# A change to a kernel

A Trainium2 kernel in raw Bass. Each change is traced through the code before it is run; then its result is given, and at the end why.

## The inputs

The reference program's inputs, by name, type and shape:

~~~text
L0_attn_a_x: float32 [4, 2048, 256]
L0_attn_a_W: float32 [256, 256]
L0_attn_a_b: float32 [256]
L0_attn_b_Wq: float32 [1024, 256]
L0_attn_b_bq: float32 [1024]
L0_attn_b_Wk: float32 [1024, 256]
L0_attn_b_bk: float32 [1024]
L0_attn_b_Wv: float32 [1024, 256]
L0_attn_b_bv: float32 [1024]
L0_attn_b_Wo: float32 [256, 1024]
L0_attn_b_bo: float32 [256]
L0_ffn_W_r: float32 [256, 256]
L0_ffn_W_k: float32 [256, 256]
L0_ffn_W_v: float32 [256, 256]
L0_ffn_mu_r: float32 [256]
L0_ffn_mu_k: float32 [256]
~~~

## The kernel

This version passes the check below. Parts that the changes do not touch are left out, as marked.

~~~python
from contextlib import ExitStack
import concourse.bass as bass
import numpy as np
from concourse import mybir
# ... lines 5 to 10 stand in the diff
P = 128
BATCH, SEQ, C = 4, 2048, 256
NBLK = BATCH * SEQ // P
BPB = SEQ // P
CK = C // P
EPS = 1e-5
HEADS, HD = 16, 64
QKV = HEADS * HD
# ... lines 19 to 26 stand in the diff
    def __call__(self, sem, count):
        if not isinstance(count, int) or count > 0:
            self.eng.wait_ge(sem, count)
def identity(nc, pool, tile, made, n=1):
    nc.gpsimd.memset(tile[:, :], 0.0).then_inc(made, 1)
    pool.wait_ge(made, n)
    nc.gpsimd.affine_select(out=tile[:, :], in_=tile[:, :], compare_op=ALU.not_equal, fill=1.0,
                            base=0, pattern=[[-1, P]], channel_multiplier=1).then_inc(made, 1)
def ffn_constants(nc, stack):
    def sb(what, shape, dt=F32):
        return stack.enter_context(nc.sbuf_tensor(f"ffn_{what}", shape, dt))
    return (sb("w_h", [P, 3, CK, C], F32R), sb("w_l", [P, 3, CK, C], F32R), sb("mu", [P, 2, CK]), sb("ident", [P, P]))
def ffn_phase(nc, sems, name, x_in, x_out, tiles, weights=None, value=None):
# ... lines 40 to 47 left out
    def sem(what):
        return sems.enter_context(nc.semaphore(f"{name}_{what}"))
    with ExitStack() as mem:
        def sb(what, shape, dt=F32):
            return mem.enter_context(nc.sbuf_tensor(f"{name}_{what}", shape, dt))
        def bank(what):
            return mem.enter_context(nc.psum_tensor(f"{name}_{what}", [P, 2, 512], F32))
        x_raw = sb("x_raw", [P, 2, CB, C])
        x = sb("x", [P, SLOTS, CB, C])
        x_new = sb("x_new", [P, 2, CB, C])
        xn = sb("xn", [P, CB, C])
# ... lines 59 to 64 left out
        carrier = sb("carrier", [P, 1])
# ... lines 66 to 75 left out
        gate = sb("gate", [P, 2, 2 * C])
        gated = sb("gated", [P, 2, 2 * C])
        if weights is not None:
            w_raw = sb("w_raw", [P, 3, CK, C])
        w_h, w_l, mu, ident = tiles
# ... lines 81 to 89 left out
        w_high = sem("w_high")
        w_low = sem("w_low")
# ... lines 92 to 112 left out
        x_made = sem("x_made")
        if value is not None:
            value_wt, value_b = value
            wa = sb("wa", [P, CK, C])
            ba = sb("ba", [P, C])
            vb = sb("vb", [P, BATCH, C])
# ... lines 119 to 128 left out
            value_now = sb("value_now", [P, C])
            value_now_made = sem("value_now_made")
        def chunk(ap, c):
            return ap[:, bass.ts(c, CB), :]
# ... lines 133 to 145 left out
        def _(sp):
            need = Need(sp)
            if value is not None:
# ... lines 149 to 159 left out
            def batch(sp, b):
                for s in range(CPB):
                    c = b * CPB + s
                    if before(b, s):
                        sp.wait_ge(x_made, c)
# ... lines 165 to 169 left out
            sp.wait_ge(x_made, CHUNKS)
# ... lines 171 to 174 left out
        def _(pool):
# ... lines 176 to 179 left out
            if weights is not None:
                identity(nc, pool, ident, ident_made, 3)
            pool.wait_ge(ident_made, 2)
            def inverse_std(n, made):
                nc.gpsimd.tensor_tensor(veps[:, :], mv[:, :, 1], eps[:, :], ALU.add).then_inc(veps_made, 1)
                pool.wait_ge(veps_made, n)
                nc.gpsimd.tensor_tensor(rstd[:, :], veps[:, :], power[:, :], ALU.pow).then_inc(made, 1)
            first = 1 if value is not None else 0
            if value is not None:
                pool.wait_ge(va_mv, 1)
                inverse_std(1, va_rstd)
            def next_value(b):
                if value is not None:
                    nc.gpsimd.tensor_copy(value_now[:, :], vb[:, b, :]).then_inc(value_now_made, 1)
            def take(b, slot, loads):
                if value is None:
                    return
                pool.wait_ge(load[slot % 2], 16 * loads)
                pool.wait_ge(value_now_made, b + 1)
                row = value_now[:, :].unsqueeze(1).broadcast_to([P, CB, C])
                nc.gpsimd.tensor_tensor(x[:, slot, :, :], x_raw[:, slot % 2, :, :], row,
                                        ALU.add).then_inc(valued, 1)
# ... lines 202 to 205 left out
            def step_of(c, s):
                pool.wait_ge(xt_made, c + 1)
                need(mix_made, 2 * c)
                for k in range(CK):
                    nc.gpsimd.tensor_tensor(step[:, k, :], xt[:, s % 2, k, 1:N + 1], xt[:, s % 2, k, 0:N],
                                            ALU.subtract).then_inc(step_made, 1)
            if value is not None:
# ... lines 213 to 220 left out
            def add_gated(c, s):
                need(stored[s % 2], 16 * (c // 2) if isinstance(c, int) else 8 * (c - s % 2))
                for h in range(2):
                    pool.wait_ge(gated_made, 2 * c + h + 1)
                    flat = lambda tile: tile.rearrange("p (h a) c -> p h (a c)", h=2)[:, h]
                    last = nc.gpsimd.tensor_tensor(flat(x_new[:, s % 2, :, :]), flat(x[:, s % SLOTS, :, :]),
                                                   gated[:, h, :], ALU.add)
                last.then_inc(x_made, 1)
            def batch(pool, b):
                for s in range(CPB):
# ... lines 231 to 235 left out
                    if remain(b, s, 3) and s == 1 and value is not None:
# ... lines 237 to 239 left out
                    if remain(b, s, 3):
                        ahead = b + (s + 3) // CPB
                        if s == 1 and value is not None:
                            next_value(ahead)
                        if value is not None:
                            need(x_made, c)
# ... lines 246 to 249 left out
        def _(dve):
            need = Need(dve)
            def moments(src, n, made):
                for j in range(CB):
                    last = nc.vector.bn_stats(stats[:, j, :], src[:, j, :])
                last.then_inc(stats_made, 1)
                dve.wait_ge(stats_made, n)
                nc.vector.memset(carrier[:, :], 0.0)
# ... lines 258 to 260 left out
            def normalize(src, made):
                for j in range(CB):
                    last = nc.vector.tensor_scalar(xn[:, j, :], src[:, j, :], mv[:, j, 0:1], rstd[:, j:j + 1],
                                                   ALU.subtract, ALU.mult)
                last.then_inc(made, 1)
            first = 1 if value is not None else 0
            if value is not None:
# ... lines 268 to 271 left out
            if weights is not None:
                dve.wait_ge(consts, 16 * 5)
                dve.wait_ge(w_high, 1)
                nc.vector.tensor_tensor(w_l[:, :, :, :], w_raw[:, :, :, :], w_h[:, :, :, :].bitcast(F32),
                                        ALU.subtract).then_inc(w_low, 1)
            if value is not None:
                for b in range(BATCH):
                    dve.wait_ge(va_done, b + 1)
                    nc.vector.tensor_tensor(vb[:, b, :], (k_ps, v_ps)[b // 2][:, b % 2, 0:C],
                                            ba[:, :], ALU.add).then_inc(vb_made, 1)
            def moments_of(c, slot):
# ... lines 283 to 285 left out
                moments(x[:, slot, :, :], c + 1 + first, mv_made)
            def normalize_of(c, slot):
                dve.wait_ge(rstd_made, c + 1)
                need(t_done, c)
                if value is not None:
                    dve.wait_ge(va_t, BATCH)
                normalize(x[:, slot, :, :], xn_made)
            def mix_of(c, s):
                need(mixh_made, 2 * c)
                need(mixl_made, 2 * c)
                for k in range(CK):
                    dve.wait_ge(step_made, CK * c + k + 1)
                    for m in (K, R):
                        last = nc.vector.scalar_tensor_tensor(
                            mix[:, m, k, :], step[:, k, :], mu[:, m, k:k + 1], xt[:, s % 2, k, 0:N],
                            ALU.mult, ALU.add)
                        if k == CK - 1:
                            last.then_inc(mix_made, 1)
            def mix_low(c, n):
# ... lines 305 to 307 left out
                nc.vector.tensor_tensor(mix_l[:, m, :, :], mix[:, m, :, :], mix_h[:, m, :, :].bitcast(F32),
                                        ALU.subtract).then_inc(mixl_made, 1)
# ... lines 310 to 316 left out
            def act_low(c):
                for m in range(CK):
                    dve.wait_ge(acth_made, CK * c + m + 1)
                    need(v_done, 2 * c)
                    nc.vector.tensor_tensor(act_l[:, m, :], act[:, m, :], act_h[:, m, :].bitcast(F32),
                                            ALU.subtract).then_inc(actl_made, 1)
            def gate_value(c):
                need(x_made, c)
                for h in range(2):
                    dve.wait_ge(gate_made, 2 * c + h + 1)
                    dve.wait_ge(v_done, 2 * c + h + 1)
                    nc.vector.tensor_tensor(gated[:, h, :], v_ps[:, h, :], gate[:, h, :],
                                            ALU.mult).then_inc(gated_made, 1)
# ... lines 330 to 348 left out
        def _(act_e):
            need = Need(act_e)
            if value is not None:
                act_e.dma_start(wa[:, :, :], value_wt.rearrange("(k p) c -> p k c", p=P)).then_inc(wa_in, 16)
                act_e.dma_start(ba[:, :], value_b.partition_broadcast(P)).then_inc(wa_in, 16)
            if weights is not None:
# ... lines 355 to 360 left out
                nc.scalar.activation(w_h[:, :, :, :], w_raw[:, :, :, :], ACT.Copy).then_inc(w_high, 1)
            if value is not None:
                act_e.wait_ge(va_t, BATCH)
                for b in range(BATCH):
                    nc.scalar.activation(mix[:, b // 2, :, (b % 2) * P:(b % 2 + 1) * P],
                                         t_ps[:, :, b * P:(b + 1) * P], ACT.Copy).then_inc(va_xt, 1)
            def transposed(c, s):
# ... lines 368 to 375 left out
                nc.scalar.activation(xt[:, s % 2, :, 0:1], before, ACT.Copy)
                nc.scalar.activation(xt[:, s % 2, :, 1:N + 1], t_ps[:, :, :], ACT.Copy).then_inc(xt_made, 1)
            def mix_high(c, n):
# ... lines 379 to 381 left out
                nc.scalar.activation(mix_h[:, m, :, :], mix[:, m, :, :], ACT.Copy).then_inc(mixh_made, 1)
            def act_high(c, m):
                act_e.wait_ge(act_made, CK * c + m + 1)
                need(v_done, 2 * c)
                nc.scalar.activation(act_h[:, m, :], act[:, m, :], ACT.Copy).then_inc(acth_made, 1)
            def take(slot, loads):
                act_e.wait_ge(load[slot % 2], 16 * loads)
                nc.scalar.activation(x[:, slot, :, :], x_raw[:, slot % 2, :, :], ACT.Copy).then_inc(valued, 1)
            if value is None:
# ... lines 391 to 396 left out
            def batch(act_e, b):
                for s in range(CPB):
# ... lines 399 to 420 left out
                    if value is None and remain(b, s, 3):
                        ahead = b + (s + 3) // CPB
                        need(x_made, c)
# ... lines 424 to 426 left out
        def _(pe):
            need = Need(pe)
            w_parts = (w_h, w_l)
            if weights is not None:
                pe.wait_ge(ident_made, 4)
            if value is not None:
# ... lines 433 to 440 left out
                for b in range(BATCH):
                    for k in range(CK):
                        last = nc.tensor.matmul((k_ps, v_ps)[b // 2][:, b % 2, 0:C],
# ... lines 444 to 455 left out
            if weights is not None:
                pe.wait_ge(w_low, 1)
            def values(c):
                pe.wait_ge(actl_made, CK * (c + 1))
                for h in range(2):
                    need(gated_made, 2 * (c - 1) + h + 1)
                    if value is not None and isinstance(c, int) and c == 0:
                        pe.wait_ge(vb_made, BATCH)
                    for j in range(2):
                        t = (2 * h + j) * P
                        for n, (wp, xp) in enumerate(TERMS):
                            for k in range(CK):
                                last = nc.tensor.matmul(
                                    v_ps[:, h, j * C:(j + 1) * C],
# ... lines 470 to 472 left out
            def batch(pe, b):
                for s in range(CPB):
# ... lines 475 to 490 left out
                    for h in range(2):
                        need(gate_made, 2 * (c - 1) + h + 1)
                        for j in range(2):
                            t = (2 * h + j) * P
                            for n, (wp, xp) in enumerate(TERMS):
                                for k in range(CK):
                                    last = nc.tensor.matmul(
                                        r_ps[:, h, j * C:(j + 1) * C],
# ... lines 499 to 503 left out
def attention_phase(nc, sems, x_in, x_out, wq_t, wk_t, wv, wo_t, bq, bk, bv, bo, cos, sin, sin_neg):
    AHEAD = 2
    WCOLS = 8
    VE = HD + 1
    HI, LO = 0, 1
    TERMS = ((HI, HI), (HI, LO), (LO, HI))
    QC, KC, VC = 0, QKV, 2 * QKV
    def sem(what):
        return sems.enter_context(nc.semaphore(f"at_{what}"))
    with ExitStack() as mem:
        def sb(what, shape, dt=F32):
# ... lines 515 to 524 stand in the diff
        nsin_sb = sb("nsin", [P, BPB, HD // 2])
        bias = sb("bias", [P, 2 * QKV])
        bv_cols = sb("bv_cols", [P, WCOLS])
        out_bias = sb("out_bias", [P, C])
# ... lines 529 to 534 stand in the diff
        x_ln = sb("x_ln", [P, 2, C])
        x_res = sb("x_res", [P, 2, C])
        stats = sb("stats", [P, 6])
        mv = sb("mv", [P, 2])
        veps = sb("veps", [P, 1])
        power = sb("power", [P, 1])
        eps = sb("eps", [P, 1])
        carrier = sb("carrier", [P, 2])
# ... lines 543 to 550 stand in the diff
        k_rope = sb("k_rope", [P, 2, 512])
        q_rope = sb("q_rope", [P, 2, 512])
        qt_h = sb("qt_h", [P, WCOLS, P], F32R)
        qt_l = sb("qt_l", [P, WCOLS, P], F32R)
        kt_h = sb("kt_h", [P, WCOLS, 2, P], F32R)
        kt_l = sb("kt_l", [P, WCOLS, 2, P], F32R)
        v_h = sb("v_h", [P, 2, HEADS, VE], F16)
# ... lines 558 to 572 stand in the diff
        tb = [pb(f"tb{n}", [P, 512]) for n in range(3)]
        tab_in = sem("tab_in")
        raw_in = [sem("raw_in0"), sem("raw_in1")]
        made = sem("made")
# ... lines 577 to 582 stand in the diff
        wo_scaled = sem("wo_scaled")
        bv_made = sem("bv_made")
        ob_done = sem("ob_done")
        out_bias_made = sem("out_bias_made")
        res_biased = sem("res_biased")
        wt_done = sem("wt_done")
        wt_high = sem("wt_high")
        wt_low = sem("wt_low")
# ... lines 591 to 614 left out
        kt_low = sem("kt_low")
        qt_high = sem("qt_high")
        qt_low = sem("qt_low")
        vp_done = sem("vp_done")
        v_high = sem("v_high")
# ... lines 620 to 626 stand in the diff
        pt_low = sem("pt_low")
        pv_done = sem("pv_done")
        inv_made = sem("inv_made")
        ctx_made = sem("ctx_made")
        tc_done = sem("tc_done")
# ... lines 632 to 634 left out
        x_made = sem("x_made")
# ... lines 636 to 638 left out
        LOW = {"pt": pt_low, "tc": ct_low, "tk": kt_low, "tq": qt_low, "tx": xt_low}
# ... lines 640 to 644 left out
        def low_count(what, i, n):
            return {"pt": 2 * NG * i + n + 1, "tc": 2 * (i - 1) + n + 1, "tk": 2 * (i + 1) + n + 1,
# ... lines 647 to 649 left out
        def wait_turn(pe, what, n, i):
            at = TURNS.index((what, n)) - 3
            step = i
            while True:
                if at < 0:
                    at, step = at + len(TURNS), step - 1
                if isinstance(step, int) and step < 0:
                    pe.wait_ge(qt_low, 2)
# ... lines 658 to 677 left out
        def _(sp):
# ... lines 679 to 681 left out
            def weights(n, ap):
                need(w_free, n - 1)
                sp.dma_start(raw[:, n % 2, :].rearrange("p (a b) -> p a b", a=ap.shape[0] // P),
                             ap.rearrange("(k p) c -> p k c", p=P)).then_inc(raw_in[n % 2], 16)
            weights(0, wk_t)
            weights(1, wq_t)
            tables = [(cos_sb[:, :, :], cos), (sin_sb[:, :, :], sin), (nsin_sb[:, :, :], sin_neg),
                      (bv_cols[:, :], bv), (out_bias[:, :], bo.partition_broadcast(P)),
                      (bias[:, 0:QKV], bq.partition_broadcast(P)), (bias[:, QKV:], bk.partition_broadcast(P))]
            for dst, src in tables:
                sp.dma_start(dst, src).then_inc(tab_in, 16)
            weights(2, wv)
            weights(3, wo_t)
            def pair(sp, j):
                for s in range(2):
# ... lines 697 to 701 left out
                    sp.dma_start(x_res[:, s, :], x_in[:, i, :]).then_inc(res_in[s], 16)
                    if exists(j, s - 1):
                        sp.wait_ge(x_made, i)
                        sp.dma_start(x_out[:, i - 1, :], x_res[:, 1 - s, :]).then_inc(stored[1 - s], 16)
            over_pairs(pair)(sp)
            sp.wait_ge(x_made, NBLK)
            sp.dma_start(x_out[:, NBLK - 1, :], x_res[:, 1, :]).then_inc(stored[1], 16)
# ... lines 709 to 711 left out
        def _(pool):
            need = Need(pool)
            def inverse_std(t):
                pool.wait_ge(mv_made, t + 1)
                need(xn_made, t)
                nc.gpsimd.tensor_tensor(veps[:, :], mv[:, 1:2], eps[:, :], ALU.add).then_inc(veps_made, 1)
# ... lines 718 to 721 left out
            nc.gpsimd.memset(masks[:, :, :], 0.0).then_inc(made, 1)
            identity(nc, pool, ident, made, 2)
            inverse_std(0)
            past = dict(compare_op=ALU.is_ge, fill=MASKED, base=0, pattern=[[1, P]], channel_multiplier=-1)
            own = dict(compare_op=ALU.is_ge, fill=MASKED, base=0, pattern=[[-1, P]], channel_multiplier=1)
            nc.gpsimd.memset(masks[:, 0, P:2 * P], MASKED).then_inc(made, 1)
            for m, half, kind in ((0, 0, own), (1, 0, own), (1, 1, past), (2, 0, past), (2, 1, own)):
                part = masks[:, m, half * P:(half + 1) * P]
                nc.gpsimd.affine_select(out=part, in_=part, **kind).then_inc(made, 1)
            nc.gpsimd.memset(kt_h[:, :, 1, :].bitcast(F32), 0.0).then_inc(made, 1)
# ... lines 732 to 736 left out
            nc.gpsimd.tensor_copy(mask_even[:, :], masks[:, 0, :]).then_inc(made, 1)
            def rope(f, ch, n, kind):
                biased_by, by, rope_sb, roped, transposed = kind
                is_q = int(rope_sb is q_rope)
                nth = 4 * f + 2 * is_q + ch + 1
                if not is_q:
                    pool.wait_ge(k_copied, 2 * f + ch + 1)
                    nc.gpsimd.tensor_tensor(proj[:, ch, :], proj[:, ch, :],
                                            bias[:, QKV + ch * 512:QKV + ch * 512 + 512], ALU.add).then_inc(k_biased, 1)
                pool.wait_ge(biased_by, 2 * f + ch + 1)
                nc.gpsimd.tensor_tensor(pool_carrier[:, :], eps[:, :], eps[:, :], ALU.add)
                part = lambda tile: tile[:, ch, :].rearrange("p (h d) -> p h d", d=HD // 2)
                nc.gpsimd.tensor_tensor(part(by_cos), part(proj), cos_sb[:, n, :].unsqueeze(1).broadcast_to(
                    [P, 16, HD // 2]), ALU.mult).then_inc(cos_made, 1)
                pool.wait_ge(cos_made, nth)
                pool.wait_ge(by, 2 * f + ch + 1)
                need(transposed, 2 * (f - 1) + ch + 1)
                nc.gpsimd.tensor_tensor(rope_sb[:, ch, :], by_cos[:, ch, :], by_sin[:, ch, :],
# ... lines 755 to 768 stand in the diff
                    if exists(j, s + 2):
                        inverse_std(i + 2)
                    pool.wait_ge(res_in[s], count(j, s))
                    pool.wait_ge(out_bias_made, 1)
                    nc.gpsimd.tensor_tensor(x_res[:, s, :], x_res[:, s, :], out_bias[:, :],
                                            ALU.add).then_inc(res_biased, 1)
                    if exists(j, s + 1):
                        for ch in range(2):
                            rope(i + 1, ch, (i + 1) % BPB, queries)
                    if exists(j, s + 2):
                        for ch in range(2):
                            rope(i + 2, ch, (i + 2) % BPB, keys)
            over_pairs(pair)(pool)
        @block.vector
        def _(dve):
            need = Need(dve)
            def moments(t, slot, loaded):
                dve.wait_ge(ln_in[slot], loaded)
                nc.vector.bn_stats(stats[:, :], x_ln[:, slot, :]).then_inc(stats_made, 1)
                dve.wait_ge(stats_made, t + 1)
                need(rstd_made, t)
                nc.vector.memset(carrier[:, 0:1], 0.0)
                nc.vector.bn_aggr(mv[:, :], stats[:, :]).then_inc(mv_made, 1)
            def normalize(t, slot):
                dve.wait_ge(rstd_made, t + 1)
# ... lines 794 to 801 stand in the diff
                low(xt_l[:, slot, :, :], bank[:, 0:C].rearrange("p (k t) -> p k t", k=CK),
                    xt_h[:, slot, :, :], xt_low)
            def sines(f, ch, n, biased, by):
                dve.wait_ge(biased, 2 * f + ch + 1)
                halves = proj[:, ch, :].rearrange("p (h e d) -> p e h d", e=2, d=HD // 2)
                out = by_sin[:, ch, :].rearrange("p (h e d) -> p e h d", e=2, d=HD // 2)
                for e, table in enumerate((nsin_sb, sin_sb)):
                    t = table[:, n, :].unsqueeze(1).broadcast_to([P, 8, HD // 2])
                    last = nc.vector.tensor_tensor(out[:, e], halves[:, 1 - e], t, ALU.mult)
# ... lines 811 to 815 left out
            def query_bias(f, ch):
                if isinstance(f, int) and f == 0:
                    dve.wait_ge(tab_in, 16 * 7)
                dve.wait_ge(q_done, 2 * f + ch + 1)
                dve.wait_ge(k_roped, 2 * f + ch + 1)
                nc.vector.tensor_tensor(proj[:, ch, :], pr_ps[:, ch, :], bias[:, ch * 512:ch * 512 + 512],
                                        ALU.add).then_inc(q_biased, 1)
# ... lines 823 to 852 stand in the diff
            dve.wait_ge(raw_in[0], 32)
            wv_raw = raw[:, 0, :].rearrange("p (a c) -> p a c", a=WCOLS)
            nc.vector.tensor_reduce(wsum[:, :], wv_raw, AX.X, ALU.add,
                                    apply_absolute_value=True).then_inc(v_chain, 1)
            dve.wait_ge(v_chain, 1)
            nc.vector.tensor_scalar(v_down[:, :], wsum[:, :], float(np.sqrt(C)) / V_TOP, 1e-30, ALU.mult,
                                    ALU.max).then_inc(v_chain, 1)
            dve.wait_ge(v_chain, 2)
            nc.vector.reciprocal(v_up[:, :], v_down[:, :]).then_inc(v_chain, 1)
            key_sines(0, 1, 0)
            dve.wait_ge(v_chain, 3)
            for a in range(WCOLS):
                last = nc.vector.tensor_scalar(wv_raw[:, a, :], wv_raw[:, a, :], v_up[:, a:a + 1], None, ALU.mult)
# ... lines 866 to 871 left out
            nc.vector.tensor_copy(bv_wide[:, :, :], bv_cols[:, :].unsqueeze(2).broadcast_to([P, WCOLS, P]))\
# ... lines 873 to 878 left out
            nc.vector.tensor_tensor(out_bias[:, :], c_ps[:, 0:C], out_bias[:, :], ALU.add).then_inc(out_bias_made, 1)
            qt_low_of(0, 1, tb[0])
            for n in range(2, 4):
                wv_low(n)
            wo_raw = raw[:, 1, :].rearrange("p (a c) -> p a c", a=WCOLS)
# ... lines 884 to 889 stand in the diff
                need(p_made, NG * bi + g - 1)
                nc.vector.memset(carrier[:, 1:2], 0.0)
# ... lines 892 to 913 stand in the diff
                    front, ahead = exists(j, s + 1), exists(j, s + 2)
                    def context(bi, g):
                        dve.wait_ge(pv_done, NG * bi + g + 1)
                        src = c_ps[:, 0:GROUP * VE].rearrange("p (h d) -> p h d", d=VE)
                        nc.vector.reciprocal(inv[:, :, :], src[:, :, HD:VE]).then_inc(inv_made, 1)
                        dve.wait_ge(inv_made, NG * bi + g + 1)
                        nc.vector.tensor_tensor(
                            ctx[:, g * GROUP * HD:(g + 1) * GROUP * HD].rearrange("p (h d) -> p h d", d=HD),
                            src[:, :, 0:HD], inv[:, :, :].broadcast_to([P, GROUP, HD]),
                            ALU.mult).then_inc(ctx_made, 1)
                    def pt_low_of(g):
                        for half in range(2):
# ... lines 926 to 932 stand in the diff
                    if front:
                        key_sines(i + 1, 1, (i + 1) % BPB)
                    if exists(j, s - 1):
                        context(i - 1, NG - 1)
                    for ch in range(2):
                        dve.wait_ge(v_high, 2 * i + ch + 1)
                        nc.vector.tensor_tensor(v_l[:, s, 8 * ch:8 * ch + 8, :],
                                                pr_ps[:, ch, :].rearrange("p (h d) -> p h d", d=HD),
                                                v_h[:, s, 8 * ch:8 * ch + 8, 0:HD], ALU.subtract).then_inc(v_low, 1)
# ... lines 942 to 953 left out
                        query_sines(i + 1, 0, (i + 1) % BPB)
                    tops(i, s, 3)
                    pt_low_of(1)
                    if ahead:
                        xt_low_of(i + 2, s, turn_bank("tx", 0))
# ... lines 959 to 966 stand in the diff
                        query_bias(i + 1, 1)
                        query_sines(i + 1, 1, (i + 1) % BPB)
                    context(i, 1)
                    pt_low_of(2)
                    if front:
                        if s == 1:
                            sel = ((j + 1) % (BPB // 2) + BPB // 2 - 1) // (BPB // 2)
                            nc.vector.tensor_copy(mask_even[:, :], masks[:, sel, :]).then_inc(mask_made, 1)
# ... lines 975 to 983 left out
            dve.wait_ge(pv_done, NG * NBLK)
            src = c_ps[:, 0:GROUP * VE].rearrange("p (h d) -> p h d", d=VE)
            nc.vector.reciprocal(inv[:, :, :], src[:, :, HD:VE]).then_inc(inv_made, 1)
            dve.wait_ge(inv_made, NG * NBLK)
            nc.vector.tensor_tensor(ctx[:, 3 * GROUP * HD:QKV].rearrange("p (h d) -> p h d", d=HD),
                                    src[:, :, 0:HD], inv[:, :, :].broadcast_to([P, GROUP, HD]),
                                    ALU.mult).then_inc(ctx_made, 1)
            for b in range(2):
# ... lines 992 to 998 stand in the diff
                nc.scalar.activation(out, in_, ACT.Copy).then_inc(sem_, 1)
            def xt_high_of(t, slot, bank):
                act.wait_ge(tx_done, t + 1)
                copy(xt_h[:, slot, :, :], bank[:, 0:C].rearrange("p (k t) -> p k t", k=CK), xt_high)
            def kt_high_of(f, b, slot, bank):
                act.wait_ge(tk_done, 2 * f + b + 1)
                copy(kt_h[:, 4 * b:4 * b + 4, slot, :], bank[:, :].rearrange("p (k t) -> p k t", k=4), kt_high)
            def qt_high_of(f, b, bank):
                act.wait_ge(tq_done, 2 * f + b + 1)
                copy(qt_h[:, 4 * b:4 * b + 4, :], bank[:, :].rearrange("p (k t) -> p k t", k=4), qt_high)
            def keys_copy(f, ch):
                act.wait_ge(k_done, 2 * f + ch + 1)
                Need(act)(q_roped, 2 * (f - 1) + ch + 1)
# ... lines 1012 to 1018 stand in the diff
                copy(w_h[:, k, VC + half * 512:VC + half * 512 + 512], s_ps[:, n % 2, :], wt_high)
            weights_high(0, KC)
            xt_high_of(0, 0, tb[0])
            weights_high(1, QC)
            xt_high_of(1, 1, tb[1])
# ... lines 1024 to 1026 left out
                kt_high_of(0, b, 0, tb[b])
            for n in range(2):
                wv_high(n)
            for b in range(2):
                qt_high_of(0, b, tb[(b + 2) % 3])
# ... lines 1032 to 1048 stand in the diff
                    front, ahead = exists(j, s + 1), exists(j, s + 2)
                    def pt_high_of(g):
                        for half in range(2):
                            n = 2 * g + half
                            act.wait_ge(pt_done, 2 * NG * i + n + 1)
                            copy(pt_h[:, g % 2, half, :], turn_bank("pt", n)[:, :], pt_high)
                    exps(i, 1)
                    for ch in range(2):
                        act.wait_ge(vp_done, 2 * i + ch + 1)
                        Need(act)(pv_done, NG * i if exists(j, s - 1) else 0)
                        copy(v_h[:, s, 8 * ch:8 * ch + 8, 0:HD],
                             pr_ps[:, ch, :].rearrange("p (h d) -> p h d", d=HD), v_high)
                    pt_high_of(0)
                    if exists(j, s - 1):
                        for b in range(2):
                            act.wait_ge(tc_done, 2 * (i - 1) + b + 1)
                            copy(ct_h[:, 4 * b:4 * b + 4, :],
# ... lines 1066 to 1086 left out
            for b in range(2):
                act.wait_ge(tc_done, 2 * (NBLK - 1) + b + 1)
                copy(ct_h[:, 4 * b:4 * b + 4, :], turn_bank("tc", b)[:, :].rearrange("p (k t) -> p k t", k=4),
                     ct_high)
        @block.tensor
        def _(pe):
            need = Need(pe)
            w = (w_h, w_l)
            wo = (wo_h, wo_l)
            xt = (xt_h, xt_l)
# ... lines 1097 to 1101 left out
            def project(slot, ch, col, done):
                for n, (xp, wp) in enumerate(TERMS):
                    for k in range(CK):
                        last = nc.tensor.matmul(pr_ps[:, ch, :], xt[xp][:, slot, k, :], w[wp][:, k, col:col + 512],
# ... lines 1106 to 1108 left out
            def key(f, ch, slot):
                need(q_biased, 2 * (f - 1) + ch + 1)
                project(slot, ch, KC + ch * 512, k_done)
            def query(ch, slot, read, read_count):
                pe.wait_ge(read, read_count + ch + 1)
                project(slot, ch, QC + ch * 512, q_done)
# ... lines 1115 to 1119 left out
            def transpose_rope(f, b, src, roped, bank, done):
                pe.wait_ge(roped, 2 * f + b + 1)
                for a in range(4):
                    last = nc.tensor.transpose(bank[:, a * P:(a + 1) * P], src[:, b, a * P:(a + 1) * P], ident[:, :])
                last.then_inc(done, 1)
# ... lines 1125 to 1131 stand in the diff
                        last = nc.tensor.matmul(c_ps[:, 0:C], (ct_h, ct_l)[xp][:, a, :], wo[wp][:, a, :],
                                                start=n == 0 and a == 0, stop=n == 2 and a == WCOLS - 1)
                last.then_inc(wo_done, 1)
            def values_product(g):
                for h in range(GROUP):
                    head = g * GROUP + h
                    out = c_ps[:, h * VE:h * VE + VE]
                    for slot in range(2):
                        ph = pt_h[:, g % 2, h // 2, ((h % 2) * 2 + slot) * P:((h % 2) * 2 + slot + 1) * P]
                        pl = pt_l[:, g % 2, h // 2, ((h % 2) * 2 + slot) * P:((h % 2) * 2 + slot + 1) * P]
                        nc.tensor.matmul(out, ph, v_h[:, slot, head, :], start=slot == 0, stop=False)
                        nc.tensor.matmul(out[:, 0:HD], ph, v_l[:, slot, head, :], start=False, stop=False)
                        last = nc.tensor.matmul(out, pl, v_h[:, slot, head, :], start=False, stop=slot == 1)
# ... lines 1145 to 1148 left out
            def wv_transposes(n):
                pe.wait_ge(v_scaled, 1)
                k, half = divmod(n, 2)
                need(wt_low, n - 1)
                for a in range(4):
                    o = 4 * half + a
                    last = nc.tensor.transpose(s_ps[:, n % 2, a * P:(a + 1) * P],
                                               raw[:, 0, o * C + k * P:o * C + (k + 1) * P], ident[:, :])
# ... lines 1157 to 1171 left out
            pe.wait_ge(raw_in[1], 32)
            for a in range(WCOLS):
                last = nc.tensor.matmul(c_ps[:, 0:C], bv_wide[:, a, :],
                                        raw[:, 1, a * C:(a + 1) * C], start=a == 0, stop=a == WCOLS - 1)
            last.then_inc(ob_done, 1)
            pe.wait_ge(kt_low, 1)
# ... lines 1178 to 1182 left out
            pe.wait_ge(wt_low, 4)
            def scores(bi, g):
                pe.wait_ge(qt_low, 2 * bi + g // 2 + 1)
                pe.wait_ge(kt_low, 2 * bi + g // 2 + 1)
                need(top_made, NG * bi + g)
                for a in range(2):
                    for n, (qp, kp) in enumerate(TERMS):
                        for e in range(2):
                            rows = slice(e * HD, (e + 1) * HD)
                            last = nc.tensor.matmul(
                                s_ps[:, e, a * 2 * P:(a + 1) * 2 * P],
                                (qt_h, qt_l)[qp][rows, 2 * g + a, :],
                                (kt_h, kt_l)[kp][rows, 2 * g + a, :, :].rearrange("p s t -> p (s t)"),
# ... lines 1196 to 1198 left out
            def pair(pe, j):
                for s in range(2):
                    i = 2 * j + s
                    front, ahead = exists(j, s + 1), exists(j, s + 2)
                    def transpose_prob(g):
                        pe.wait_ge(p_made, NG * i + g + 1)
                        for half in range(2):
                            wait_turn(pe, "pt", 2 * g + half, i)
                            bank = turn_bank("pt", 2 * g + half)
                            for a in range(4):
                                h, slot = 2 * half + a // 2, a % 2
                                last = nc.tensor.transpose(bank[:, a * P:(a + 1) * P],
                                                           prob[:, g % 2, h, slot * P:(slot + 1) * P], ident[:, :])
# ... lines 1212 to 1219 left out
                    if exists(j, s - 1):
                        pe.wait_ge(pt_low, 2 * NG * i)
                        pe.wait_ge(ctx_made, NG * i - 1)
                        values_product(NG - 1)
                    transpose_prob(0)
                    scores(i, 2)
                    if exists(j, s - 1):
                        pe.wait_ge(ctx_made, NG * i)
# ... lines 1228 to 1234 left out
                    pe.wait_ge(pt_low, 2 * NG * i + 2)
# ... lines 1236 to 1241 left out
                    pe.wait_ge(ctx_made, NG * i + 1)
# ... lines 1243 to 1249 left out
                    pe.wait_ge(pt_low, 2 * NG * i + 4)
                    if exists(j, s - 1):
                        pe.wait_ge(x_made, i)
# ... lines 1253 to 1265 left out
                    pe.wait_ge(pt_low, 2 * NG * i + 6)
                    pe.wait_ge(ctx_made, NG * i + 2)
# ... lines 1268 to 1270 left out
            pe.wait_ge(pt_low, 2 * NG * NBLK)
            pe.wait_ge(ctx_made, NG * NBLK - 1)
            values_product(NG - 1)
            pe.wait_ge(ctx_made, NG * NBLK)
# ... lines 1275 to 1278 left out
def build(nc, x, wa_t, ba, wq_t, bq, wk_t, bk, wv, bv, wo_t, bo, wr_t, wkk_t, wvv_t, mu_r, mu_k, cos, sin, sin_neg,
          out):
    x1 = nc.dram_tensor("x_after_ffn", (P, NBLK, C), F32, kind="Internal").ap()
    x2 = nc.dram_tensor("x_after_attention", (P, NBLK, C), F32, kind="Internal").ap()
# ... lines 1283 to 1292 left out
def kernel(**inputs):
# ... lines 1294 to 1300 left out
    arrays = {
        "x": lay(a["L0_attn_a_x"].reshape(NBLK, P, C).transpose(1, 0, 2)),
# ... lines 1303 to 1305 left out
        "wv": lay(a["L0_attn_b_Wv"]), "bv": lay(a["L0_attn_b_bv"].reshape(QKV // P, P).T),
# ... lines 1307 to 1314 left out
    out = nc.dram_tensor("out_x", (P, NBLK, C), _mybir.dt.float32, kind="ExternalOutput").ap()
# ... lines 1316 to 1318 left out
    return lay(got.transpose(1, 0, 2)).reshape(BATCH, SEQ, C)
~~~

## The check

Each version is built for the chip and then run in the instruction-level simulator with its race detector on. The run must end, and the outputs must be finite and agree with the reference within bounds. A version can fail by a data race, a semaphore race, a deadlock, NaN or inf, wrong values, a read of memory that it has not written, or a refusal by the build. The simulator fills memory that was never written with NaN and refuses most reads of bytes that still belong to an earlier tile.

## Change 1, to the kernel above

~~~diff
--- before.py
+++ after.py
@@ -5,6 +5,7 @@
 F32 = mybir.dt.float32
 F32R = mybir.dt.float32r
 F16 = mybir.dt.float16
+U32 = mybir.dt.uint32
 ALU = mybir.AluOpType
 ACT = mybir.ActivationFunctionType
 AX = mybir.AxisListType
@@ -19,8 +20,12 @@
 GROUP = 4
 NG = HEADS // GROUP
 SCALE = 1.0 / float(np.sqrt(HD))
-MASKED = -1e30
+MASKED = 1e30
 V_TOP = 2.0**14
+W_TOP = 2.0**10
+S_LEAST = 2.0**-10
+O_LEAST = 2.0**-60
+EXPONENT = 0x7F800000
 class Need:
     def __init__(self, eng):
         self.eng = eng
@@ -515,10 +520,10 @@
             return mem.enter_context(nc.sbuf_tensor(f"at_{what}", shape, dt))
         def pb(what, shape):
             return mem.enter_context(nc.psum_tensor(f"at_{what}", shape, F32))
-        w_h = sb("w_h", [P, CK, 3 * QKV], F32R)
-        w_l = sb("w_l", [P, CK, 3 * QKV], F32R)
-        wo_h = sb("wo_h", [P, WCOLS, C], F32R)
-        wo_l = sb("wo_l", [P, WCOLS, C], F32R)
+        w_h = sb("w_h", [P, CK, 3 * QKV], F16)
+        w_l = sb("w_l", [P, CK, 3 * QKV], F16)
+        wo_h = sb("wo_h", [P, WCOLS, C], F16)
+        wo_l = sb("wo_l", [P, WCOLS, C], F16)
         raw = sb("raw", [P, 2, CK * QKV])
         cos_sb = sb("cos", [P, BPB, HD // 2])
         sin_sb = sb("sin", [P, BPB, HD // 2])
@@ -529,6 +534,12 @@
         wsum = sb("wsum", [P, WCOLS])
         v_down = sb("v_down", [P, WCOLS])
         v_up = sb("v_up", [P, WCOLS])
+        w_max = sb("w_max", [P, 3])
+        w_top = sb("w_top", [P, 3])
+        w_pow = sb("w_pow", [P, 3])
+        w_up = sb("w_up", [P, 3])
+        o_down = sb("o_down", [P, 1])
+        s_scale = sb("s_scale", [P, 1])
         masks = sb("masks", [P, 3, 2 * P])
         mask_even = sb("mask_even", [P, 2 * P])
         ident = sb("ident", [P, P])
@@ -543,8 +554,8 @@
         pool_carrier = sb("pool_carrier", [P, 1])
         rstd = sb("rstd", [P, 1])
         xn = sb("xn", [P, C])
-        xt_h = sb("xt_h", [P, 2, CK, P], F32R)
-        xt_l = sb("xt_l", [P, 2, CK, P], F32R)
+        xt_h = sb("xt_h", [P, 2, CK, P], F16)
+        xt_l = sb("xt_l", [P, 2, CK, P], F16)
         proj = sb("proj", [P, 2, 512])
         by_cos = sb("by_cos", [P, 2, 512])
         by_sin = sb("by_sin", [P, 2, 512])
@@ -558,15 +569,14 @@
         v_l = sb("v_l", [P, 2, HEADS, HD], F16)
         masked = sb("masked", [P, 2, GROUP, 2 * P])
         top = sb("top", [P, 2, GROUP])
-        shift = sb("shift", [P, 2, GROUP])
         prob = sb("prob", [P, 2, GROUP, 2 * P])
         bv_wide = prob[:, 0, :, :].rearrange("p a (b c) -> p (a b) c", b=2)
         pt_h = sb("pt_h", [P, 2, 2, 512], F16)
         pt_l = sb("pt_l", [P, 2, 2, 512], F16)
         inv = sb("inv", [P, GROUP, 1])
         ctx = raw[:, 1, 0:QKV]
-        ct_h = sb("ct_h", [P, WCOLS, P], F32R)
-        ct_l = sb("ct_l", [P, WCOLS, P], F32R)
+        ct_h = sb("ct_h", [P, WCOLS, P], F16)
+        ct_l = sb("ct_l", [P, WCOLS, P], F16)
         s_ps = pb("s_ps", [P, 2, 512])
         pr_ps = pb("pr_ps", [P, 2, 512])
         c_ps = pb("c_ps", [P, 512])
@@ -577,6 +587,11 @@
         w_high = sem("w_high")
         w_low = sem("w_low")
         w_free = sem("w_free")
+        w_maxed = sem("w_maxed")
+        w_topped = sem("w_topped")
+        w_chain = sem("w_chain")
+        w_upped = sem("w_upped")
+        bias_scaled = sem("bias_scaled")
         v_bound = sem("v_bound")
         v_chain = sem("v_chain")
         v_scaled = sem("v_scaled")
@@ -620,7 +635,6 @@
         v_low = sem("v_low")
         s_done = sem("s_done")
         top_made = sem("top_made")
-        shift_made = sem("shift_made")
         p_made = sem("p_made")
         pt_done = sem("pt_done")
         pt_high = sem("pt_high")
@@ -755,14 +769,22 @@
                                         ALU.add).then_inc(roped, 1)
             keys = (k_biased, k_by, k_rope, k_roped, tk_done)
             queries = (q_biased, q_by, q_rope, q_roped, tq_done)
+            def weights_top(n):
+                pool.wait_ge(w_maxed, n + 1)
+                nc.gpsimd.partition_all_reduce(w_top[:, n:n + 1], w_max[:, n:n + 1], P,
+                                               bass.bass_isa.ReduceOp.max).then_inc(w_topped, 1)
+            weights_top(0)
             inverse_std(1)
+            weights_top(1)
             pool.wait_ge(tab_in, 16 * 7)
+            pool.wait_ge(bias_scaled, 1)
             for ch in range(2):
                 rope(0, ch, 0, keys)
             for ch in range(2):
                 rope(0, ch, 0, queries)
             for ch in range(2):
                 rope(1, ch, 1, keys)
+            weights_top(2)
             def pair(pool, j):
                 for s in range(2):
                     i = 2 * j + s
@@ -794,8 +816,8 @@
                 need(tx_done, t)
                 nc.vector.tensor_scalar(xn[:, :], x_ln[:, slot, :], mv[:, 0:1], rstd[:, :],
                                         ALU.subtract, ALU.mult).then_inc(xn_made, 1)
-            def low(out, src, high, sem_, dt=F32):
-                high = high.bitcast(F32) if dt is F32 else high
+            def low(out, src, high, sem_, dt=F16):
+                high = high.bitcast(F32) if dt is F32R else high
                 nc.vector.tensor_tensor(out, src, high, ALU.subtract).then_inc(sem_, 1)
             def xt_low_of(t, slot, bank):
                 dve.wait_ge(xt_high, t + 1)
@@ -823,30 +845,61 @@
             def kt_low_of(f, b, slot, bank):
                 dve.wait_ge(kt_high, 2 * f + b + 1)
                 low(kt_l[:, 4 * b:4 * b + 4, slot, :], bank[:, :].rearrange("p (k t) -> p k t", k=4),
-                    kt_h[:, 4 * b:4 * b + 4, slot, :], kt_low)
+                    kt_h[:, 4 * b:4 * b + 4, slot, :], kt_low, F32R)
             def qt_low_of(f, b, bank):
                 dve.wait_ge(qt_high, 2 * f + b + 1)
                 low(qt_l[:, 4 * b:4 * b + 4, :], bank[:, :].rearrange("p (k t) -> p k t", k=4),
-                    qt_h[:, 4 * b:4 * b + 4, :], qt_low)
+                    qt_h[:, 4 * b:4 * b + 4, :], qt_low, F32R)
+            def weights_scale(n):
+                if n == 2:
+                    dve.wait_ge(wo_scaled, 1)
+                else:
+                    dve.wait_ge(raw_in[n], 16)
+                nc.vector.tensor_reduce(w_max[:, n:n + 1], raw[:, min(n, 1), :], AX.X, ALU.max,
+                                        apply_absolute_value=True).then_inc(w_maxed, 1)
+            def weights_power(n):
+                dve.wait_ge(w_topped, n + 1)
+                nc.vector.tensor_scalar(w_pow[:, n:n + 1].bitcast(U32), w_top[:, n:n + 1].bitcast(U32),
+                                        EXPONENT, None, ALU.bitwise_and).then_inc(w_chain, 1)
+                dve.wait_ge(w_chain, 3 * n + 1)
+                nc.vector.tensor_scalar(w_pow[:, n:n + 1], w_pow[:, n:n + 1], O_LEAST if n == 2 else S_LEAST, 1.0 / W_TOP, ALU.max,
+                                        ALU.mult).then_inc(w_chain, 1)
+                dve.wait_ge(w_chain, 3 * n + 2)
+                nc.vector.reciprocal(w_up[:, n:n + 1], w_pow[:, n:n + 1]).then_inc(w_chain, 1)
+                dve.wait_ge(w_chain, 3 * n + 3)
+                nc.vector.memset(carrier[:, 0:1], 0.0).then_inc(w_upped, 1)
             def weights_low(n, col):
                 dve.wait_ge(w_high, n + 1)
                 for k in range(CK):
-                    last = nc.vector.tensor_tensor(
-                        w_l[:, k, col:col + QKV], raw[:, n, k * QKV:(k + 1) * QKV],
-                        w_h[:, k, col:col + QKV].bitcast(F32), ALU.subtract)
+                    last = nc.vector.scalar_tensor_tensor(
+                        w_l[:, k, col:col + QKV], raw[:, n, k * QKV:(k + 1) * QKV], w_up[:, n:n + 1],
+                        w_h[:, k, col:col + QKV], ALU.mult, ALU.subtract)
                 last.then_inc(w_free, 1)
+            def scales_of_scores():
+                dve.wait_ge(tab_in, 16 * 7)
+                nc.vector.tensor_scalar(bias[:, 0:QKV], bias[:, 0:QKV], w_up[:, 1:2], None, ALU.mult)
+                nc.vector.tensor_scalar(bias[:, QKV:], bias[:, QKV:], w_up[:, 0:1], None,
+                                        ALU.mult).then_inc(bias_scaled, 1)
+                nc.vector.scalar_tensor_tensor(s_scale[:, :], w_pow[:, 0:1], -SCALE, w_pow[:, 1:2],
+                                               ALU.mult, ALU.mult).then_inc(bias_scaled, 1)
+                dve.wait_ge(bias_scaled, 2)
             def wv_low(n):
                 dve.wait_ge(wt_high, n + 1)
                 k, half = divmod(n, 2)
                 cols = VC + half * 512
                 nc.vector.tensor_tensor(w_l[:, k, cols:cols + 512], (s_ps[:, 0, :], s_ps[:, 1, :])[n % 2],
-                                        w_h[:, k, cols:cols + 512].bitcast(F32), ALU.subtract).then_inc(wt_low, 1)
+                                        w_h[:, k, cols:cols + 512], ALU.subtract).then_inc(wt_low, 1)
             moments(0, 0, 16)
             normalize(0, 0)
+            weights_scale(0)
             moments(1, 1, 16)
+            weights_scale(1)
+            weights_power(0)
             weights_low(0, KC)
             xt_low_of(0, 0, tb[0])
             normalize(1, 1)
+            weights_power(1)
+            scales_of_scores()
             weights_low(1, QC)
             xt_low_of(1, 1, tb[1])
             key_sines(0, 0, 0)
@@ -884,6 +937,7 @@
             for a in range(WCOLS):
                 last = nc.vector.tensor_scalar(wo_raw[:, a, :], wo_raw[:, a, :], v_down[:, a:a + 1], None, ALU.mult)
             last.then_inc(wo_scaled, 1)
+            weights_scale(2)
             key_sines(1, 0, 1)
             def tops(bi, odd, g):
                 dve.wait_ge(s_done, NG * bi + g + 1)
@@ -892,22 +946,22 @@
                 for h in range(GROUP):
                     last = nc.vector.tensor_tensor_reduce(
                         out=masked[:, g % 2, h, :], in0=s_ps[:, h % 2, (h // 2) * 2 * P:(h // 2 + 1) * 2 * P],
-                        in1=masks[:, 2, :] if odd else mask_even[:, :], scale=1.0, scalar=-3e38,
-                        op0=ALU.add, op1=ALU.max, accum_out=top[:, g % 2, h:h + 1])
+                        in1=masks[:, 2, :] if odd else mask_even[:, :], scale=s_scale[:, :], scalar=3e38,
+                        op0=ALU.add, op1=ALU.min, accum_out=top[:, g % 2, h:h + 1])
                 last.then_inc(top_made, 1)
-                dve.wait_ge(top_made, NG * bi + g + 1)
-                nc.vector.tensor_scalar(shift[:, g % 2, :], top[:, g % 2, :], -SCALE, None,
-                                        ALU.mult).then_inc(shift_made, 1)
             def ct_low_of(bi, b):
                 dve.wait_ge(ct_high, 2 * bi + b + 1)
                 low(ct_l[:, 4 * b:4 * b + 4, :], turn_bank("tc", b)[:, :].rearrange("p (k t) -> p k t", k=4),
                     ct_h[:, 4 * b:4 * b + 4, :], ct_low)
             dve.wait_ge(made, MADE)
             tops(0, False, 0)
+            weights_power(2)
+            nc.vector.tensor_copy(o_down[:, :], w_pow[:, 2:3]).then_inc(w_low, 1)
             dve.wait_ge(w_high, 3)
-            nc.vector.tensor_tensor(wo_l[:, :, :], wo_raw, wo_h[:, :, :].bitcast(F32),
-                                    ALU.subtract).then_inc(w_low, 1)
-            dve.wait_ge(w_low, 1)
+            nc.vector.scalar_tensor_tensor(wo_l[:, :, :].rearrange("p a c -> p (a c)"), raw[:, 1, :], w_up[:, 2:3],
+                                           wo_h[:, :, :].rearrange("p a c -> p (a c)"),
+                                           ALU.mult, ALU.subtract).then_inc(w_low, 1)
+            dve.wait_ge(w_low, 2)
             def pair(dve, j):
                 for s in range(2):
                     i = 2 * j + s
@@ -926,7 +980,7 @@
                             n = 2 * g + half
                             dve.wait_ge(pt_high, 2 * NG * i + n + 1)
                             low(pt_l[:, g % 2, half, :], turn_bank("pt", n)[:, :], pt_h[:, g % 2, half, :],
-                                pt_low, F16)
+                                pt_low)
                     tops(i, s, 1)
                     if ahead:
                         moments(i + 2, s, count(j, s + 2))
@@ -959,8 +1013,8 @@
                     if exists(j, s - 1):
                         dve.wait_ge(wo_done, i)
                         dve.wait_ge(res_biased, i)
-                        nc.vector.tensor_tensor(x_res[:, 1 - s, :], c_ps[:, 0:C], x_res[:, 1 - s, :],
-                                                ALU.add).then_inc(x_made, 1)
+                        nc.vector.scalar_tensor_tensor(x_res[:, 1 - s, :], c_ps[:, 0:C], o_down[:, :],
+                                                       x_res[:, 1 - s, :], ALU.mult, ALU.add).then_inc(x_made, 1)
                     if front:
                         kt_low_of(i + 1, 0, 1 - s, turn_bank("tk", 0))
                         qt_low_of(i + 1, 0, turn_bank("tq", 0))
@@ -992,7 +1046,8 @@
                 ct_low_of(NBLK - 1, b)
             dve.wait_ge(wo_done, NBLK)
             dve.wait_ge(res_biased, NBLK)
-            nc.vector.tensor_tensor(x_res[:, 1, :], c_ps[:, 0:C], x_res[:, 1, :], ALU.add).then_inc(x_made, 1)
+            nc.vector.scalar_tensor_tensor(x_res[:, 1, :], c_ps[:, 0:C], o_down[:, :], x_res[:, 1, :],
+                                           ALU.mult, ALU.add).then_inc(x_made, 1)
         @block.scalar
         def _(act):
             def copy(out, in_, sem_):
@@ -1012,7 +1067,9 @@
                 copy(proj[:, ch, :], pr_ps[:, ch, :], k_copied)
             def weights_high(n, col):
                 act.wait_ge(raw_in[n], 16)
-                copy(w_h[:, :, col:col + QKV], raw[:, n, :].rearrange("p (k c) -> p k c", k=CK), w_high)
+                act.wait_ge(w_upped, n + 1)
+                nc.scalar.activation(w_h[:, :, col:col + QKV], raw[:, n, :].rearrange("p (k c) -> p k c", k=CK),
+                                     ACT.Copy, scale=w_up[:, n:n + 1]).then_inc(w_high, 1)
             def wv_high(n):
                 act.wait_ge(wt_done, n + 1)
                 k, half = divmod(n, 2)
@@ -1032,17 +1089,19 @@
             for n in range(2, 4):
                 wv_high(n)
             keys_copy(1, 0)
-            act.wait_ge(wo_scaled, 1)
-            copy(wo_h[:, :, :], raw[:, 1, :].rearrange("p (a c) -> p a c", a=WCOLS), w_high)
             keys_copy(1, 1)
             def exps(bi, g):
-                act.wait_ge(shift_made, NG * bi + g + 1)
+                act.wait_ge(top_made, NG * bi + g + 1)
                 Need(act)(pt_done, 2 * (NG * bi + g - 1))
                 for h in range(GROUP):
                     last = nc.scalar.activation(prob[:, g % 2, h, :], masked[:, g % 2, h, :], ACT.Exp,
-                                                bias=shift[:, g % 2, h:h + 1], scale=SCALE)
+                                                bias=top[:, g % 2, h:h + 1], scale=-1.0)
                 last.then_inc(p_made, 1)
             exps(0, 0)
+            act.wait_ge(wo_scaled, 1)
+            act.wait_ge(w_upped, 3)
+            nc.scalar.activation(wo_h[:, :, :], raw[:, 1, :].rearrange("p (a c) -> p a c", a=WCOLS), ACT.Copy,
+                                 scale=w_up[:, 2:3]).then_inc(w_high, 1)
             def pair(act, j):
                 for s in range(2):
                     i = 2 * j + s
@@ -1125,7 +1184,7 @@
             def output(bi):
                 pe.wait_ge(ct_low, 2 * (bi + 1))
                 if isinstance(bi, int) and bi == 0:
-                    pe.wait_ge(w_low, 1)
+                    pe.wait_ge(w_low, 2)
                     pe.wait_ge(out_bias_made, 1)
                 for n, (xp, wp) in enumerate(TERMS):
                     for a in range(WCOLS):
~~~

### Trace

1. The diff, hunk by hunk.
- Constants: `U32`; `MASKED` becomes 1e30; `W_TOP`, `S_LEAST`, `O_LEAST` and `EXPONENT` are new.
- `w_h/w_l`, `wo_h/wo_l`, `xt_h/xt_l` and `ct_h/ct_l` go from F32R to F16. New small SBUF tiles are `w_max`, `w_top`, `w_pow`, `w_up` (3 columns each), `o_down` and `s_scale`. `shift` is removed.
- Semaphores `w_maxed`, `w_topped`, `w_chain`, `w_upped` and `bias_scaled` are added; `shift_made` is removed.
- Pool: `weights_top(0)`, `(1)`, `(2)` and a wait on `bias_scaled`.
- Vector: `low` defaults to F16; `weights_scale`, `weights_power` and `scales_of_scores` are new; `weights_low`, `tops`, the `wo_l` write and the final add change.
- Scalar: scaled high copies; `exps` waits on `top_made`; the `wo_h` copy moves behind `exps(0, 0)`.
- Tensor: `output(0)` waits for `w_low` 2.

2. `low` dtypes. Do F16 highs get a bitcast to F32? `high.bitcast(F32) if dt is F32R else high`: the xt, ct and pt callers take the default. `kt_low_of` and `qt_low_of` pass F32R, and their tiles are still F32R. Each pair matches its tile.

3. F16 range. `w_pow` is the exponent part of the global maximum, times 2^-10, so scaled weights stay below 2^11. Scaled wv rows obey |w|·2^14/(16·sum|w|) ≤ 1024. Values are bounded by 2^14, and so is ctx. All fit F16.

4. Scores. Keys carry 1/pow0 and queries 1/pow1, biases included (`w_up[:, 0:1]` on the key half, `w_up[:, 1:2]` on the query half). `s_scale` = -SCALE·pow0·pow1. If the scale applies to `in0` before the add, `masked` is the negated score plus 1e30 where masked, `min` gives minus the maximum, and `scale=-1.0` with bias `top` gives exp(s - max). Whether `tensor_tensor_reduce` scales before or after `op0`, and whether it takes a pointer there, the Trainium skill does not say. This stays open.

5. The first two weight scales, run by hand. Vector: `moments(0)`, `normalize(0)`, `weights_scale(0)` (`w_maxed` 1), `moments(1)`, `weights_scale(1)` (`w_maxed` 2), then `weights_power(0)` waits `w_topped` 1. Pool reaches `weights_top(0)` after `inverse_std(0)` and its masks, and needs only `w_maxed` 1, so it delivers. Then `inverse_std(1)` needs `mv_made` 2, already issued ahead of the waiting Vector instruction, and `weights_top(1)` needs `w_maxed` 2. Vector later waits `w_topped` 2. No cycle here.

6. Same-engine reads in `weights_power`: the AND, the max/mult and the reciprocal each have a wait on `w_chain` 3n+1, 3n+2, 3n+3. The `memset` that raises `w_upped` follows the last wait, so Scalar sees a finished `w_up` column.

7. `scales_of_scores`: `tab_in` 112 comes from SP, whose seven table loads precede `weights(2)` and its `w_free` wait. Pool waits `bias_scaled` 1, raised by the key half it reads. Vector waits 2 before `query_bias` and `tops` read `bias` and `s_scale`. Ordered.

8. The third scale. Who can be waiting when Vector reaches `weights_power(2)`? Vector's tail before the loop is: `last.then_inc(wo_scaled, 1)`, `weights_scale(2)` (`w_maxed` 3), `key_sines(1, 0, 1)`, `dve.wait_ge(made, MADE)`, `tops(0, False, 0)`, `weights_power(2)`, whose first line is `dve.wait_ge(w_topped, n + 1)`, so `w_topped` ≥ 3.

9. The third increment of `w_topped` is Pool's `weights_top(2)`, placed after
`for ch in range(2): rope(1, ch, 1, keys)`.
Pool runs its program in order, so both of these ropes must pass their waits first. `rope` contains `pool.wait_ge(by, 2 * f + ch + 1)`, with `by` = `k_by` in `keys`. For f=1, ch=0 the value is 3; for f=1, ch=1 it is 4.

10. Who raises `k_by` to 4? The calls printed for Vector are `key_sines(0, 0, 0)`, `key_sines(0, 1, 0)` and `key_sines(1, 0, 1)`: three sets. The fourth, for block 1 half 1, is in `pair`: `if front: key_sines(i + 1, 1, (i + 1) % BPB)`, at i=0. It follows `tops(i, s, 1)`, hence comes after `weights_power(2)` on the same queue. The increment line inside `sines` is left out, but the `2 * f + ch + 1` count fixes one increment per call. Could a left-out prologue line hold `key_sines(1, 1, 1)` as well? Then i=0 would issue it twice and `k_by` would run one ahead of that count. Nothing printed supports this, and the lines from `key_sines(1, 0, 1)` to the loop are essentially all visible.

11. The cycle: Vector stands at `w_topped` ≥ 3; that needs Pool's `weights_top(2)`; Pool stands in `rope(1, 1, 1, keys)` at `k_by` ≥ 4; that needs Vector's `key_sines(1, 1, 1)`, behind the stuck wait. In the version before, Vector had no Pool dependency of this kind at that point: it waited only for `w_high` 3, which Scalar gave after `wo_scaled`. Pool could stay in `rope(1, 1)` until Vector entered the loop.

12. Does Vector get as far as this wait? `key_sines(1, 0, 1)` needs `k_biased` 3, from Pool's `rope(1, 0)` after `k_copied` 3; `keys_copy(1, 0)` still stands on Scalar ahead of `exps`. `tops(0, False, 0)` needs `s_done` 1 and the masks. Nothing there waits on the fourth `k_by`. Even if Vector stopped earlier, the result would still be a hang.

13. Scalar's move: `exps(0, 0)` needs `top_made` 1, which Vector raises before `weights_power(2)`. The `wo_h` copy then waits `w_upped` 3, so Scalar joins the stall. The count `w_low` 2 is consistent: one increment from the `o_down` copy, one from `wo_l`. `o_down` is read only after that wait. The removed `shift_made` wait is replaced by Scalar's wait on `top_made`.

14. Weighing. The wait cycle between Vector and Pool is present on every schedule, since both queues are in order. It is met before the first output block. The open points are the `scale` operand of `tensor_tensor_reduce` and the integer immediate of `bitwise_and`; either could lead to a refusal by the build, but no printed line shows it. The forecast is a deadlock: `w_topped` stays at 2 and `k_by` at 3.

Verdict before the run: it deadlocks (chance of passing: 4 in 100).

### Result

The version deadlocked.

~~~text
DeadlockException: Deadlock detected!
simulate(): machine quiescent with 55 timeline(s) still parked — deadlock:
  core 0 I-2708: parked on SemWait { wait: SyncWait { sync_type: semaphore, id: 210, ant_name: Some("at_x_made"), wait_mode: sem_ge_imm, wait_value: Some(1), wait_reg: None }, receive_overhead_ns: 0 }
  core 0 I-2868: parked on SemWait { wait: SyncWait { sync_type: semaphore, id: 184, ant_name: Some("at_k_by"), wait_mode: sem_ge_imm, wait_value: Some(4), wait_reg: None }, receive_overhead_ns: 8 }
  core 0 I-3271: parked on SemWait { wait: SyncWait { sync_type: semaphore, id: 149, ant_name: Some("at_w_topped"), wait_mode: sem_ge_imm, wait_value: Some(3), wait_reg: None }, receive_overhead_ns: 7 }
  core 0 I-4083: parked on SemWait { wait: SyncWait { sync_type: semaphore, id: 151, ant_name: Some("at_w_upped"), wait_mode: sem_ge_imm, wait_value: Some(3), wait_reg: None }, receive_overhead_ns: 8 }
[cut]
~~~

## Trying a fix

Step 11 found it: I-2868 is Pool parked at `at_k_by` 4, I-3271 is Vector at `at_w_topped` 3, and I-4083 is Scalar at `at_w_upped` 3 behind them. `weights_top(2)` must precede `rope(1, 1, 1, keys)`; the rest of the message is cut.

~~~diff
--- before.py
+++ after.py
@@ -783,7 +783,7 @@
             for ch in range(2):
                 rope(0, ch, 0, queries)
-            for ch in range(2):
-                rope(1, ch, 1, keys)
+            rope(1, 0, 1, keys)
             weights_top(2)
+            rope(1, 1, 1, keys)
             def pair(pool, j):
                 for s in range(2):
~~~

Vector issues `weights_scale(2)` before `key_sines(1, 0, 1)`, so when `rope(1, 0, 1, keys)` passes `k_by` 3, `w_maxed` 3 needs nothing further from Pool. `w_topped` 3 then frees Vector, which raises `w_upped` 3 and later `k_by` 4. No count changes and no tile is added. The remaining risk is a hidden fault in the loop: the scale order in `tensor_tensor_reduce` or F16 accuracy. A pass is likelier than not. Chance of passing: 85 in 100.

The patched version gave wrong values.

~~~text
output 0 (4, 2048, 256): relative error 7.309e-02 (under 2e-2 is asked for); farthest at (3, 124, 146): -1.8205677270889282 for -0.8664641976356506
~~~

### A second try, on top of the first

The first cause held: the hang is gone and a second fault shows. The message gives relative error 7.309e-02, finite, far beyond F16 rounding. It likely comes from step 4's open point, the place of `scale` in `tensor_tensor_reduce`. If it follows `op0`, a masked score is (s + 1e30) times the negative `s_scale`: huge and negative. `ALU.min` takes it as `top`, so `exps` gives masked columns 1 and allowed columns 0: finite but wrong. `MASKED = 1e30` beside `-SCALE` sets this off. A repair must keep masked entries large and positive. A negative `w_pow[:, 0:1]` negates key weights and key bias through `w_up` and makes `s_scale` positive, right in either order. Flipping `MASKED` would suit one order only.

~~~diff
--- before.py
+++ after.py
@@ -863,5 +863,6 @@
                                         EXPONENT, None, ALU.bitwise_and).then_inc(w_chain, 1)
                 dve.wait_ge(w_chain, 3 * n + 1)
-                nc.vector.tensor_scalar(w_pow[:, n:n + 1], w_pow[:, n:n + 1], O_LEAST if n == 2 else S_LEAST, 1.0 / W_TOP, ALU.max,
+                nc.vector.tensor_scalar(w_pow[:, n:n + 1], w_pow[:, n:n + 1], O_LEAST if n == 2 else S_LEAST,
+                                        (-1.0 if n == 0 else 1.0) / W_TOP, ALU.max,
                                         ALU.mult).then_inc(w_chain, 1)
                 dve.wait_ge(w_chain, 3 * n + 2)
~~~

`ALU.max` still acts on the positive exponent part before the signed factor. The reciprocal, both key weight parts and the key bias share the sign, so PSUM holds negated scores, and a positive `s_scale` keeps them negated. Masked entries stay huge and positive in either order, `min` picks minus the allowed maximum, and `exps` drops them. No count or tile changes. The risk is that the wrong values come from elsewhere, since the message names no instruction. Chance of passing: 82 in 100.

The patched version passed the check.

The run bears out the second cause: with `scale` ahead of `op0`, the sign change would give the same `masked` values, so the pass points to `scale` after `op0`. It tests both hunks together; the run of the first try already showed the hang gone. The patched version was not run on a chip. It cures both faults and gives up no part of the change. Flipping `MASKED` should serve as well, in the order shown.

## Why change 1 failed

An instruction behind an unmet wait on its own queue cannot release that wait; this follows from the code's program order. The Trainium skill's hang page names unsatisfiable waits as a cause of hangs, so a chip would hang too (not run). Before the change, Vector waited at that point for `w_high` 3, which Scalar gives, and not for a reply from Pool.

The second fault's rule: a scale applied after an add also scales the mask, so a negative factor flips the mask's sign. Before the change `scale=1.0` made the order of the two indifferent.

The trace in hindsight. Steps 8 to 11 decided the hang. Step 10 rested on the left-out increment line of `sines`; the parked wait on `k_by` 4 supports it.

The run of the change itself settles the build doubts of step 14: it reached the simulator, so the build accepts the pointer `scale` and the `bitwise_and` immediate. Step 4's condition, that the scale applies to `in0` before the add, is not met by what the runs show. Step 4 rightly left the order open, but step 14 weighed it only as a possible refusal by the build, while it led to wrong values behind the hang.

To carry over. When a change adds a round trip between two in-order queues, list what the answering queue must pass before its reply, and check that none of those waits is met only by work behind the asking wait. Here that meant counting the `key_sines` calls issued ahead of `weights_power(2)`. Where the order of a scale and an add is open, try the masked entry's sign both ways.
